# Expert-result scatter from the SBUF result ring to the token-ordered DRAM buffer in the mixture-of-experts stage

A Trainium2 kernel in raw Bass, reviewed for correctness before it was run.

## The reference

~~~python
import numpy as np
import jax
import jax.numpy as jnp
def _softmax(x, axis=-1):
    return jax.nn.softmax(x, axis=axis)
def _gelu(x):
    return jax.nn.gelu(x, approximate=True)
def _silu(x):
    return jax.nn.silu(x)
def _sigmoid(x):
    return jax.nn.sigmoid(x)
def _layernorm(x, axis=-1, eps=1e-05):
    m = jnp.mean(x, axis=axis, keepdims=True)
    v = jnp.var(x, axis=axis, keepdims=True)
    return (x - m) / jnp.sqrt(v + eps)
def _scatter_add(tgt, idx, src, axis=0):
    return tgt.at[idx].add(src)
def _segment_sum(src, seg, n):
    return jax.ops.segment_sum(src, seg, n)
kernel_name = 'mk_hybrid_d1_jaxref_r8_848a8b'
def setup_inputs(seed: int=0):
    np.random.seed(seed)
    _w = jnp.asarray
    def _L0_attn_a_setup():
        import jax, jax.numpy as jnp
        import numpy as np
        N_KV_HEAD = 8
        GROUP_SIZE = 4
        ROPE_BASE = 10000.0
        def _rope(x):
            t, d = (x.shape[-2], x.shape[-1])
            j = jnp.arange(d // 2, dtype=jnp.float32)
            theta = jnp.asarray(ROPE_BASE, jnp.float32) ** (-2.0 * j / d)
            pos = (jnp.arange(t, dtype=jnp.float32) + 1.0)[:, None]
            ang = pos * theta[None, :]
            C = jnp.concatenate([ang, ang], axis=-1)
            x2 = jnp.concatenate([-x[..., d // 2:], x[..., :d // 2]], axis=-1)
            return x * jnp.cos(C) + x2 * jnp.sin(C)
        key = jax.random.key(seed)
        ks = jax.random.split(key, 9)
        b, t, e = (2, 256, 256)
        kv = e // GROUP_SIZE
        s_in = 1.0 / np.sqrt(e)
        return {'x': jax.random.normal(ks[0], (b, t, e), jnp.float32), 'Wq': jax.random.normal(ks[1], (e, e), jnp.float32) * s_in, 'bq': jax.random.normal(ks[2], (e,), jnp.float32) * 0.01, 'Wk': jax.random.normal(ks[3], (kv, e), jnp.float32) * s_in, 'bk': jax.random.normal(ks[4], (kv,), jnp.float32) * 0.01, 'Wv': jax.random.normal(ks[5], (kv, e), jnp.float32) * s_in, 'bv': jax.random.normal(ks[6], (kv,), jnp.float32) * 0.01, 'Wo': jax.random.normal(ks[7], (e, e), jnp.float32) * s_in, 'bo': jax.random.normal(ks[8], (e,), jnp.float32) * 0.01}
    _L0_attn_a_in = _L0_attn_a_setup()
    def _L0_attn_b_setup():
        import jax, jax.numpy as jnp
        import numpy as np
        import math
        EMBED_DIM = 256
        NUM_HEADS = 16
        DEPTH = 12
        HEAD_DIM = EMBED_DIM // NUM_HEADS // 2
        LAMBDA_INIT = 0.8 - 0.6 * math.exp(-0.3 * DEPTH)
        def _diff_attn(query, Wq, Wk, Wv, Wo, lq1, lk1, lq2, lk2, g):
            B, T, E = query.shape
            H, D = (NUM_HEADS, HEAD_DIM)
            S = T
            scaling = D ** (-0.5)
            q = (query @ Wq.T).reshape(B, T, 2 * H, D).transpose(0, 2, 1, 3)
            k = (query @ Wk.T).reshape(B, S, 2 * H, D).transpose(0, 2, 1, 3)
            v = (query @ Wv.T).reshape(B, S, H, 2 * D).transpose(0, 2, 1, 3)
            q = q * scaling
            attn = jnp.einsum('bhtd,bhsd->bhts', q, k)
            attn = jnp.nan_to_num(attn)
            causal = jnp.triu(jnp.full((T, S), -jnp.inf, attn.dtype), k=1)
            attn = jax.nn.softmax(attn + causal, axis=-1)
            lam1 = jnp.exp(jnp.sum(lq1 * lk1))
            lam2 = jnp.exp(jnp.sum(lq2 * lk2))
            lam = lam1 - lam2 + LAMBDA_INIT
            attn = attn.reshape(B, H, 2, T, S)
            attn = attn[:, :, 0] - lam * attn[:, :, 1]
            out = jnp.einsum('bhts,bhsd->bhtd', attn, v)
            rms = jax.lax.rsqrt(jnp.mean(out * out, axis=-1, keepdims=True) + 1e-05)
            out = out * rms * g
            out = out * (1.0 - LAMBDA_INIT)
            out = out.transpose(0, 2, 1, 3).reshape(B, T, H * 2 * D)
            return out @ Wo.T
        key = jax.random.key(seed)
        ks = jax.random.split(key, 9)
        B, T, E = (2, 256, EMBED_DIM)
        s = 1.0 / math.sqrt(E)
        return {'query': jax.random.normal(ks[0], (B, T, E), jnp.float32), 'Wq': jax.random.normal(ks[1], (E, E), jnp.float32) * s, 'Wk': jax.random.normal(ks[2], (E, E), jnp.float32) * s, 'Wv': jax.random.normal(ks[3], (E, E), jnp.float32) * s, 'Wo': jax.random.normal(ks[4], (E, E), jnp.float32) * s, 'lambda_q1': jax.random.normal(ks[5], (HEAD_DIM,), jnp.float32) * 0.1, 'lambda_k1': jax.random.normal(ks[6], (HEAD_DIM,), jnp.float32) * 0.1, 'lambda_q2': jax.random.normal(ks[7], (HEAD_DIM,), jnp.float32) * 0.1, 'lambda_k2': jax.random.normal(ks[8], (HEAD_DIM,), jnp.float32) * 0.1, 'subln_weight': jnp.ones((2 * HEAD_DIM,), jnp.float32)}
    _L0_attn_b_in = _L0_attn_b_setup()
    def _L0_ffn_setup():
        import jax, jax.numpy as jnp
        import numpy as np
        DIM = 256
        INTER = 176
        E = 16
        TOPK = 4
        G = 4
        TOPK_G = 2
        N_SHARED = 2
        SHARED_INTER = N_SHARED * INTER
        ROUTE_SCALE = 1.0
        def _moe_forward(x, Wg, W1, W3, W2, Ws1, Ws3, Ws2):
            B, S, D = x.shape
            xt = x.reshape(-1, D)
            T = xt.shape[0]
            scores = jax.nn.softmax(xt @ Wg.T, axis=-1)
            sg = scores.reshape(T, G, E // G)
            group_scores = sg.max(axis=-1)
            gidx = jax.lax.top_k(group_scores, TOPK_G)[1]
            gmask = jax.nn.one_hot(gidx, G, dtype=jnp.float32).sum(axis=1) > 0
            masked = jnp.where(gmask[:, :, None], sg, -jnp.inf).reshape(T, E)
            topi = jax.lax.top_k(masked, TOPK)[1]
            weights = jnp.take_along_axis(scores, topi, axis=1) * ROUTE_SCALE
            combine = jnp.zeros((T, E), xt.dtype).at[jnp.arange(T)[:, None], topi].add(weights)
            h = jax.nn.silu(jnp.einsum('td,eid->eti', xt, W1)) * jnp.einsum('td,eid->eti', xt, W3)
            expert_out = jnp.einsum('eti,edi->etd', h, W2)
            y = jnp.einsum('etd,te->td', expert_out, combine)
            z = jax.nn.silu(xt @ Ws1.T) * (xt @ Ws3.T) @ Ws2.T
            return (y + z).reshape(B, S, D)
        key = jax.random.key(seed)
        ks = jax.random.split(key, 8)
        s = 0.02
        x = jax.random.normal(ks[0], (1, 256, DIM), dtype=jnp.float32)
        Wg = jax.random.normal(ks[1], (E, DIM), dtype=jnp.float32) * s
        W1 = jax.random.normal(ks[2], (E, INTER, DIM), dtype=jnp.float32) * s
        W3 = jax.random.normal(ks[3], (E, INTER, DIM), dtype=jnp.float32) * s
        W2 = jax.random.normal(ks[4], (E, DIM, INTER), dtype=jnp.float32) * s
        Ws1 = jax.random.normal(ks[5], (SHARED_INTER, DIM), dtype=jnp.float32) * s
        Ws3 = jax.random.normal(ks[6], (SHARED_INTER, DIM), dtype=jnp.float32) * s
        Ws2 = jax.random.normal(ks[7], (DIM, SHARED_INTER), dtype=jnp.float32) * s
        return {'x': x, 'Wg': Wg, 'W1': W1, 'W3': W3, 'W2': W2, 'Ws1': Ws1, 'Ws3': Ws3, 'Ws2': Ws2}
    _L0_ffn_in = _L0_ffn_setup()
    _d = {'L0_attn_a_x': _L0_attn_a_in['x'], 'L0_attn_a_Wq': _L0_attn_a_in['Wq'], 'L0_attn_a_bq': _L0_attn_a_in['bq'], 'L0_attn_a_Wk': _L0_attn_a_in['Wk'], 'L0_attn_a_bk': _L0_attn_a_in['bk'], 'L0_attn_a_Wv': _L0_attn_a_in['Wv'], 'L0_attn_a_bv': _L0_attn_a_in['bv'], 'L0_attn_a_Wo': _L0_attn_a_in['Wo'], 'L0_attn_a_bo': _L0_attn_a_in['bo'], 'L0_attn_b_Wq': _L0_attn_b_in['Wq'], 'L0_attn_b_Wk': _L0_attn_b_in['Wk'], 'L0_attn_b_Wv': _L0_attn_b_in['Wv'], 'L0_attn_b_Wo': _L0_attn_b_in['Wo'], 'L0_attn_b_lambda_q1': _L0_attn_b_in['lambda_q1'], 'L0_attn_b_lambda_k1': _L0_attn_b_in['lambda_k1'], 'L0_attn_b_lambda_q2': _L0_attn_b_in['lambda_q2'], 'L0_attn_b_lambda_k2': _L0_attn_b_in['lambda_k2'], 'L0_attn_b_subln_weight': _L0_attn_b_in['subln_weight'], 'L0_ffn_Wg': _L0_ffn_in['Wg'], 'L0_ffn_W1': _L0_ffn_in['W1'], 'L0_ffn_W3': _L0_ffn_in['W3'], 'L0_ffn_W2': _L0_ffn_in['W2'], 'L0_ffn_Ws1': _L0_ffn_in['Ws1'], 'L0_ffn_Ws3': _L0_ffn_in['Ws3'], 'L0_ffn_Ws2': _L0_ffn_in['Ws2']}
    _x0 = _d['L0_attn_a_x']
    _d['L0_attn_a_x'] = jax.random.normal(jax.random.fold_in(jax.random.key(seed), 1), (4, 512, 256), dtype=_x0.dtype)
    del _x0
    return _d
def reference(L0_attn_a_x, L0_attn_a_Wq, L0_attn_a_bq, L0_attn_a_Wk, L0_attn_a_bk, L0_attn_a_Wv, L0_attn_a_bv, L0_attn_a_Wo, L0_attn_a_bo, L0_attn_b_Wq, L0_attn_b_Wk, L0_attn_b_Wv, L0_attn_b_Wo, L0_attn_b_lambda_q1, L0_attn_b_lambda_k1, L0_attn_b_lambda_q2, L0_attn_b_lambda_k2, L0_attn_b_subln_weight, L0_ffn_Wg, L0_ffn_W1, L0_ffn_W3, L0_ffn_W2, L0_ffn_Ws1, L0_ffn_Ws3, L0_ffn_Ws2):
    def _L0_attn_a_ref(x, Wq, bq, Wk, bk, Wv, bv, Wo, bo):
        import jax, jax.numpy as jnp
        import numpy as np
        N_KV_HEAD = 8
        GROUP_SIZE = 4
        ROPE_BASE = 10000.0
        def _rope(x):
            t, d = (x.shape[-2], x.shape[-1])
            j = jnp.arange(d // 2, dtype=jnp.float32)
            theta = jnp.asarray(ROPE_BASE, jnp.float32) ** (-2.0 * j / d)
            pos = (jnp.arange(t, dtype=jnp.float32) + 1.0)[:, None]
            ang = pos * theta[None, :]
            C = jnp.concatenate([ang, ang], axis=-1)
            x2 = jnp.concatenate([-x[..., d // 2:], x[..., :d // 2]], axis=-1)
            return x * jnp.cos(C) + x2 * jnp.sin(C)
        b, t, e = x.shape
        h, g = (N_KV_HEAD, GROUP_SIZE)
        d = e // (h * g)
        q = x @ Wq.T + bq
        k = x @ Wk.T + bk
        v = x @ Wv.T + bv
        q = q.reshape(b, t, h, g, d).transpose(0, 3, 2, 1, 4)
        k = k.reshape(b, t, h, d).transpose(0, 2, 1, 3)
        v = v.reshape(b, t, h, d).transpose(0, 2, 1, 3)
        q = _rope(q)
        k = _rope(k)
        scale = jnp.asarray(np.sqrt(d), x.dtype)
        att = jnp.einsum('bghqd,bhkd->bghqk', q, k) / scale
        causal = jnp.tril(jnp.ones((t, t), bool))
        att = jnp.where(causal, att, -jnp.inf)
        att = jax.nn.softmax(att, axis=-1)
        y = jnp.einsum('bghqk,bhkd->bghqd', att, v)
        y = y.transpose(0, 3, 2, 1, 4).reshape(b, t, e)
        return y @ Wo.T + bo
    def _L0_attn_b_ref(query, Wq, Wk, Wv, Wo, lambda_q1, lambda_k1, lambda_q2, lambda_k2, subln_weight):
        import jax, jax.numpy as jnp
        import numpy as np
        import math
        EMBED_DIM = 256
        NUM_HEADS = 16
        DEPTH = 12
        HEAD_DIM = EMBED_DIM // NUM_HEADS // 2
        LAMBDA_INIT = 0.8 - 0.6 * math.exp(-0.3 * DEPTH)
        def _diff_attn(query, Wq, Wk, Wv, Wo, lq1, lk1, lq2, lk2, g):
            B, T, E = query.shape
            H, D = (NUM_HEADS, HEAD_DIM)
            S = T
            scaling = D ** (-0.5)
            q = (query @ Wq.T).reshape(B, T, 2 * H, D).transpose(0, 2, 1, 3)
            k = (query @ Wk.T).reshape(B, S, 2 * H, D).transpose(0, 2, 1, 3)
            v = (query @ Wv.T).reshape(B, S, H, 2 * D).transpose(0, 2, 1, 3)
            q = q * scaling
            attn = jnp.einsum('bhtd,bhsd->bhts', q, k)
            attn = jnp.nan_to_num(attn)
            causal = jnp.triu(jnp.full((T, S), -jnp.inf, attn.dtype), k=1)
            attn = jax.nn.softmax(attn + causal, axis=-1)
            lam1 = jnp.exp(jnp.sum(lq1 * lk1))
            lam2 = jnp.exp(jnp.sum(lq2 * lk2))
            lam = lam1 - lam2 + LAMBDA_INIT
            attn = attn.reshape(B, H, 2, T, S)
            attn = attn[:, :, 0] - lam * attn[:, :, 1]
            out = jnp.einsum('bhts,bhsd->bhtd', attn, v)
            rms = jax.lax.rsqrt(jnp.mean(out * out, axis=-1, keepdims=True) + 1e-05)
            out = out * rms * g
            out = out * (1.0 - LAMBDA_INIT)
            out = out.transpose(0, 2, 1, 3).reshape(B, T, H * 2 * D)
            return out @ Wo.T
        return _diff_attn(query, Wq, Wk, Wv, Wo, lambda_q1, lambda_k1, lambda_q2, lambda_k2, subln_weight)
    def _L0_ffn_ref(x, Wg, W1, W3, W2, Ws1, Ws3, Ws2):
        import jax, jax.numpy as jnp
        import numpy as np
        DIM = 256
        INTER = 176
        E = 16
        TOPK = 4
        G = 4
        TOPK_G = 2
        N_SHARED = 2
        SHARED_INTER = N_SHARED * INTER
        ROUTE_SCALE = 1.0
        def _moe_forward(x, Wg, W1, W3, W2, Ws1, Ws3, Ws2):
            B, S, D = x.shape
            xt = x.reshape(-1, D)
            T = xt.shape[0]
            scores = jax.nn.softmax(xt @ Wg.T, axis=-1)
            sg = scores.reshape(T, G, E // G)
            group_scores = sg.max(axis=-1)
            gidx = jax.lax.top_k(group_scores, TOPK_G)[1]
            gmask = jax.nn.one_hot(gidx, G, dtype=jnp.float32).sum(axis=1) > 0
            masked = jnp.where(gmask[:, :, None], sg, -jnp.inf).reshape(T, E)
            topi = jax.lax.top_k(masked, TOPK)[1]
            weights = jnp.take_along_axis(scores, topi, axis=1) * ROUTE_SCALE
            combine = jnp.zeros((T, E), xt.dtype).at[jnp.arange(T)[:, None], topi].add(weights)
            h = jax.nn.silu(jnp.einsum('td,eid->eti', xt, W1)) * jnp.einsum('td,eid->eti', xt, W3)
            expert_out = jnp.einsum('eti,edi->etd', h, W2)
            y = jnp.einsum('etd,te->td', expert_out, combine)
            z = jax.nn.silu(xt @ Ws1.T) * (xt @ Ws3.T) @ Ws2.T
            return (y + z).reshape(B, S, D)
        return _moe_forward(x, Wg, W1, W3, W2, Ws1, Ws3, Ws2)
    x = L0_attn_a_x
    x = x + _L0_attn_a_ref(_layernorm(x, axis=-1), L0_attn_a_Wq, L0_attn_a_bq, L0_attn_a_Wk, L0_attn_a_bk, L0_attn_a_Wv, L0_attn_a_bv, L0_attn_a_Wo, L0_attn_a_bo)
    x = x + _L0_ffn_ref(_layernorm(x, axis=-1), L0_ffn_Wg, L0_ffn_W1, L0_ffn_W3, L0_ffn_W2, L0_ffn_Ws1, L0_ffn_Ws3, L0_ffn_Ws2)
    x = x + _L0_attn_b_ref(_layernorm(x, axis=-1), L0_attn_b_Wq, L0_attn_b_Wk, L0_attn_b_Wv, L0_attn_b_Wo, L0_attn_b_lambda_q1, L0_attn_b_lambda_k1, L0_attn_b_lambda_q2, L0_attn_b_lambda_k2, L0_attn_b_subln_weight)
    x = x + _L0_ffn_ref(_layernorm(x, axis=-1), L0_ffn_Wg, L0_ffn_W1, L0_ffn_W3, L0_ffn_W2, L0_ffn_Ws1, L0_ffn_Ws3, L0_ffn_Ws2)
    return x
_drawn_inputs = setup_inputs
def setup_inputs(seed=0):
    import zlib
    import numpy as np
    out = dict(_drawn_inputs(seed))
    spreads = {'L0_attn_b_subln_weight': (1.0, 0.6)}
    factors = {'L0_attn_a_bq': 8.0,
     'L0_attn_a_bk': 8.0,
     'L0_attn_a_bv': 4.888,
     'L0_attn_a_bo': 5.628,
     'L0_attn_b_lambda_q1': 8.0,
     'L0_attn_b_lambda_k1': 8.0,
     'L0_attn_b_lambda_q2': 38.728,
     'L0_attn_b_lambda_k2': 35.0,
     'L0_ffn_Wg': 8.0,
     'L0_ffn_W1': 8.0,
     'L0_ffn_W3': 8.0,
     'L0_ffn_W2': 8.0,
     'L0_ffn_Ws1': 4.104,
     'L0_ffn_Ws3': 3.665,
     'L0_ffn_Ws2': 4.763}
    for name, (base, spread) in spreads.items():
        noise = np.random.default_rng([zlib.crc32(name.encode()), seed]).standard_normal(out[name].shape)
        drawn = base * np.exp(spread * noise) if base else spread * noise
        out[name] = jnp.asarray(drawn.astype(out[name].dtype))
    for name, factor in factors.items():
        out[name] = (out[name] * factor).astype(out[name].dtype)
    return out
~~~

## The kernel before

This version passed the check below.

Parts that the change does not touch are left out, as marked.

~~~python
from contextlib import ExitStack
import math
import numpy as np
import concourse.bass as bass
from concourse import mybir
F32 = mybir.dt.float32
BF16 = mybir.dt.bfloat16
I32 = mybir.dt.int32
ACT = mybir.ActivationFunctionType
ALU = mybir.AluOpType
X = mybir.AxisListType.X
ds = bass.ds
P = 128
B, T, E = 4, 512, 256
TB = T // P
NT = B * TB
CE = E // P
G = 8
HG = 4
D = 8
KQ = 48
KM = 51
PR = HG // 2
UNITS = 5
SPAIRS = 5
LOOK = 6
BLOCKS = {"a": 3, "b": 4}
SLOT_N = B * G
LAST_S = SLOT_N - LOOK
ONES2 = 1.0 + 16256.0 / 2 ** 23
IN_DMAS = 8 * 16
RINGP = 3
RING = 8
SCALE = float(D) ** -0.5
MASK = -3.0e38
EPS = 1e-5
LAMBDA_INIT = 0.8 - 0.6 * math.exp(-0.3 * 12)
NE, INTER, SHARED = 16, 176, 352
TOPK = 4
TH = NT // 2
NJ = 80
EW = E + 2 * TOPK
ROWS = NT * P * TOPK
PAIRS = NT // 2
KEPT_PAIRS = 6
LOADS = NJ // 8 + 1
XR = 8
EARLY_T = 10
EARLY = 24
assert (ROWS + NE * (P - 1)) // P <= NJ <= P and NJ % XR == 0 and PAIRS == XR
assert EARLY * P <= EARLY_T * P * TOPK - NE * (P - 1)
SCH = [(0, 128), (128, 128), (256, 96)]
M_DMAS = 2 * 16
# ... lines 54 to 62 left out
def build(nc, ins, out):
    ctx = ExitStack()
    with ctx:
        def sb(name, shape, dt=F32):
            return ctx.enter_context(nc.sbuf_tensor(name, shape, dt))
        def sem(name):
            return ctx.enter_context(nc.semaphore(name))
# ... lines 70 to 75 left out
        o_g = o_s + 2 * CE * SHARED + 3 * E
        o_w = o_g + XR * EW
        arena = sb("arena", [P, max(o_p + RING * 1024, o_w + 3 * 512 + 2 * INTER, o_w + 2048)])
        px = arena[:, 0:2048].rearrange("p (i t) -> p i t", i=4)
# ... lines 80 to 87 left out
        ws2 = arena[:, o_g - 3 * E:o_g].rearrange("p (c e) -> p c e", c=3)
        xg = arena[:, o_g:o_w].rearrange("p (q e) -> p q e", q=XR)
        xm = xg[:, :, E:EW].rearrange("p q (a k) -> p q a k", a=2)
        xgT = arena[:, o_w:o_w + 512].rearrange("p (a c t) -> p a c t", a=2, c=CE)
# ... lines 92 to 122 left out
        xnT = xnT2[:, 0]
        yt = xnT2[:, :, :, :].rearrange("p a c t -> p (a c t)").rearrange("p (q e) -> p q e", q=XR)
        c_f = sb("c_f", [P, 128 + 16 + 256 + 16 + NJ + 16 + XR + NT * TOPK + 4])
        c_b = sb("c_b", [P, 128 + 256 + 256 + 256], BF16)
        wqkv = sb("wqkv", [P, CE, 768])
# ... lines 128 to 164 left out
        x_slots = nc.dram_tensor("x_slots", (NJ * P, EW), F32).ap()
        q_d = {s: nc.dram_tensor("q_" + s, (B, 2, 6, P, T), BF16).ap() for s in "ab"}
        k_d = {s: nc.dram_tensor("k_" + s, (B, BLOCKS[s] - 2, 3, P, T), BF16).ap() for s in "ab"}
        y_tok = nc.dram_tensor("y_tok", (ROWS + XR * P, E), F32).ap()
        pair_ps = ctx.enter_context(nc.psum_tensor("pair_ps", [P, RINGP, 2, 512], F32))
        st_ps = pair_ps[:, 0:2].rearrange("p r a c -> p r (a c)")
        s_ps = pair_ps[:, 2]
        o_ps = ctx.enter_context(nc.psum_tensor("o_ps", [P, 512], F32))
        t_ps = ctx.enter_context(nc.psum_tensor("t_ps", [P, 512], F32))
# ... lines 174 to 183 left out
        o += 16
        nowhere = c_f[:, o:o + XR]
        rows_i = c_f[:, o + XR:o + XR + NT * TOPK].rearrange("p (t k) -> p t k", t=NT)
        o += XR + NT * TOPK
        lane, lane_late = c_f[:, o:o + 1], c_f[:, o + 1:o + 2]
        lane_slot = {"f": c_f[:, o + 2:o + 3], "h": c_f[:, o + 3:o + 4]}
# ... lines 190 to 197 left out
        S = {}
# ... lines 199 to 246 left out
                sp.dma_start(qT[r:r + 3, h0:h0 + 8, :], mT[24 * par:24 * par + 24, :]).then_inc(sm("t_m_rows"), 16)
        def sp_stacks(sp, s, m, name):
            b, g = m // G, m % G
            for par in range(2):
                lo, h0 = 64 * par, 8 * par + 2 * (g % 4)
                q = q_d[s][b, g // 4].rearrange("a (d h) t -> (a d) (h t)", h=16)
                sp.dma_start(qT[lo:lo + KQ, 2 * g:2 * g + 2, :].rearrange("p r t -> p (r t)"),
                             q[:, h0 * T:(h0 + 2) * T]).then_inc(sm(name), 16)
                if s == "b":
                    k, dst, w = k_d[s][b, g // 4], kT[lo:lo + KQ, 2 * g:2 * g + 2, :], 2
                else:
                    k, dst, w, h0 = k_d[s][b, 0], kT[lo:lo + KQ, g:g + 1, :], 1, 8 * par + g
                k = k.rearrange("a (d h) t -> (a d) (h t)", h=16)[:, h0 * T:(h0 + w) * T]
                dst = dst.rearrange("p r t -> p (r t)")
                for r, rows in ((0, 24), (24, 16), (40, 8)):
                    sp.dma_start(dst[r:r + rows], k[0:rows]).then_inc(sm(name), 16)
        def sp_store_parts(sp, s, b):
            n = BLOCKS[s]
            for i in range(n):
                sp.wait_ge(sm(s + "_lo"), n * b + i + 1)
                if i % 2 == 0:
                    q = q_d[s][b, i // 2].rearrange("a p t -> p a t")
                    for part, a, m in ((0, 0, 3), (1, 3, 2), (2, 5, 1)):
                        sp.dma_start(q[:, a:a + m], parts[:, i, part].unsqueeze(1).to_broadcast([P, m, T]))\
                            .then_inc(sm(f"kept{i}"), 16)
                else:
                    sp.dma_start(k_d[s][b, i // 2].rearrange("a p t -> p a t"), parts[:, i]).then_inc(sm(f"kept{i}"), 16)
        def sp_attn(sp, s):
            sp_store_parts(sp, s, 0)
            sp.wait_ge(sm("k_ones"), 1 + ahead(s, 1))
            sp.wait_ge(sm("kept0"), kept(s, 0, 1))
            sp.wait_ge(sm("kept1"), kept(s, 1, 1))
            for m in range(G):
                if m >= 2:
                    sp.wait_ge(sm(f"in{m % 2}"), IN_DMAS * (m // 2 + ahead(s, SLOT_N // 2)))
                if m == 3:
                    sp_store_parts(sp, s, 1)
                if m == 4:
                    for i in range(2, BLOCKS[s]):
                        sp.wait_ge(sm(f"kept{i}"), kept(s, i, 1))
                if m == 5:
                    sp_store_parts(sp, s, 2)
                sp_stacks(sp, s, m, f"in{m % 2}")
            sp_move_maxima(sp, s, 0)
            sp_store_parts(sp, s, 3)
            for i in range(BLOCKS[s]):
                sp.wait_ge(sm(f"kept{i}"), kept(s, i, B))
            for n in range(SLOT_N - G):
                if n % 4 == 3:
                    sp_move_maxima(sp, s, (n + 1) // 4)
                sp.wait_ge(sm("t_st_done"), 5 * n + 5 + ahead(s, UNITS * SLOT_N))
                sp_stacks(sp, s, n + G, f"in{n % 2}")
                if s == "a" and n < NJ // 4:
                    sp.dma_start(x_slots[n * 4 * P:(n + 1) * 4 * P, :].rearrange("(a p) e -> p a e", p=P),
                                 zero.unsqueeze(1).to_broadcast([P, 4, EW])).then_inc(sm("slots_clear"), 16)
            sp_move_maxima(sp, s, 2 * B - 1)
        def sp_ffn_weights(sp, f, attn):
            sp.wait_ge(sm(attn + "_norm_done"), B * G)
            n = f + "_w"
            sp.dma_start(ws13[:, 0], ins["ws1"].rearrange("(c p) n -> p c n", p=P)).then_inc(sm(n), 16)
            sp.dma_start(ws13[:, 1], ins["ws3"].rearrange("(c p) n -> p c n", p=P)).then_inc(sm(n), 16)
            sp.dma_start(ws2[:, 0:2], ins["ws2"][0:256, :].rearrange("(c p) n -> p c n", p=P)).then_inc(sm(n), 16)
            sp.dma_start(ws2[0:96, 2], ins["ws2"][256:352, :]).then_inc(sm(n), 16)
            for c in range(CE):
                sp.dma_start(w13[:, c], ins["w13"][c * P:(c + 1) * P]).then_inc(sm(n + "e"), 16)
                sp.dma_start(w2[:, c], ins["w2"][:, c * P:(c + 1) * P, :].rearrange("e p d -> p e d"))\
                    .then_inc(sm(n + "e"), 16)
        def sp_ffn_slots(sp, f):
            def load(row, q):
                sp.dma_start(xg[:, q, :], x_slots[ds(row, P), :]).then_inc(sm(f"load{q}"), 16)
            def row_of(j):
                return sp.value_load(first_row[0:1, j:j + 1], min_val=0, max_val=(NJ - 1) * P)
            sp.wait_ge(sm("e_order"), 1 + past(f, 1))
            sp.wait_ge(sm("scat0"), 16 * EARLY_T * TOPK * (1 + past(f, 1)))
            for j in range(NJ):
                if j >= XR:
                    sp.wait_ge(sm("e_x_tr"), j - XR + 1 + past(f, NJ))
                    sp.wait_ge(sm("e_dest"), (j - XR) // 4 + 1 + past(f, NJ // 4))
                if j == EARLY:
                    sp.wait_ge(sm("scat1"), 16 * (NT - EARLY_T) * TOPK * (1 + past(f, 1)))
                load(row_of(j), j % XR)
        def sp_ffn_back(sp, f):
            for q in range(XR):
                sp.wait_ge(sm(f"store{q}"), 16 * (NJ // XR) * (1 + past(f, 1)))
            rows = y_tok[0:ROWS, :].rearrange("(t p k) e -> p t (k e)", p=P, k=TOPK)
            for n in range(PAIRS):
                if n >= KEPT_PAIRS:
                    sp.wait_ge(sm(f + "_x"), 2 * (n - KEPT_PAIRS) + 2)
                sp.dma_start(back[n % KEPT_PAIRS].rearrange("p t k e -> p t (k e)"), rows[:, 2 * n:2 * n + 2, :])\
                    .then_inc(sm(f"load{n}"), 16)
        @block.sync
        def _(sp):
            sp.dma_start(x_sb[:, 0:4, :], x_d[:, 0:4, :]).then_inc(sm("x_in0"), 16)
            sp.dma_start(c_f[:], ins["c_f"]).then_inc(sm("consts"), 16)
            for i in range(1, B):
                sp.dma_start(x_sb[:, 4 * i:4 * i + 4, :], x_d[:, 4 * i:4 * i + 4, :]).then_inc(sm(f"x_in{i}"), 16)
            sp.dma_start(y_flat[:, 0:896], ins["c_b"]).then_inc(sm("to_cast"), 16)
            sp_attn_weights(sp, "a")
            sp.dma_start(wg[:], ins["wg"].rearrange("(c p) n -> p c n", p=P)).then_inc(sm("g_w"), 16)
            sp.wait_ge(sm("zeroed"), 1)
            sp_attn(sp, "a")
            sp_ffn_weights(sp, "f", "a")
            sp.wait_ge(sm("a_out_x"), NT)
            sp_attn_weights(sp, "b")
            sp.dma_start(wo[:], ins["b_wo"].rearrange("(c p) n -> p c n", p=P)).then_inc(sm("b_w"), 16)
            sp_ffn_slots(sp, "f")
            sp_ffn_back(sp, "f")
            sp_attn(sp, "b")
            sp_ffn_weights(sp, "h", "b")
            sp_ffn_slots(sp, "h")
            sp_ffn_back(sp, "h")
            for b in range(B):
                sp.wait_ge(sm("h_x"), (b + 1) * TB)
                sp.dma_start(out_d[:, b * TB:(b + 1) * TB, :], x_sb[:, b * TB:(b + 1) * TB, :]).then_inc(sm("stored"), 16)
            sp.wait_ge(sm("stored"), 16 * B)
        def pool_rotated(pool, b):
            def add(i):
                pool.wait_ge(sm("a_t2"), 3 * b + i + 1)
                pool.tensor_tensor(px[:, i], px[:, i], pswap[:, i], ALU.add).then_inc(sm("a_sum"), 1)
            def rest(i):
                pool.wait_ge(sm("a_hi"), 3 * b + i + 1)
                pool.tensor_tensor(pswap[:, i], px[:, i], parts[:, i, 0], ALU.subtract).then_inc(sm("a_r"), 1)
            def low(i):
                pool.wait_ge(sm("a_mid"), 3 * b + i + 1)
                pool.tensor_tensor(parts[:, i, 2], pswap[:, i], parts[:, i, 1], ALU.subtract).then_inc(sm("a_lo"), 1)
            add(0)
            add(1)
            rest(0)
            add(2)
            rest(1)
            low(0)
            rest(2)
            low(1)
            low(2)
        def pool_parts(pool, b, i):
            j = BLOCKS["b"] * b + i
            ch = Chain(pool, sm("parts_chain"), j)
            pool.wait_ge(sm("b_rest"), j + 1)
            ch(pool.tensor_copy(parts[:, i, 1], px[:, i]))
            pool.tensor_tensor(parts[:, i, 2], px[:, i], parts[:, i, 1], ALU.subtract).then_inc(sm("b_lo"), 1)
        def pool_m_split(pool, s, hp):
            ch = Chain(pool, sm("m_chain"), hp * 3 + ahead(s, 3 * 2 * B))
            m = nm[:, hp % 2].rearrange("p t (a r) -> p t a r", a=2)
            rest = nr[:, 0].rearrange("p t (a r) -> p t a r", a=2)
            pool.wait_ge(sm("t_m_done"), hp + 1 + ahead(s, 2 * B))
            ch(pool.tensor_copy(ms[:, :, :, 0, :], m))
            ch(pool.tensor_tensor(rest, m, ms[:, :, :, 0, :], ALU.subtract))
            ch(pool.tensor_copy(ms[:, :, :, 1, :], rest))
            pool.tensor_tensor(ms[:, :, :, 2, :], rest, ms[:, :, :, 1, :], ALU.subtract).then_inc(sm("t_m_split"), 1)
        def pool_causal(pool, s, n, u):
            pool.wait_ge(sm("t_exp_done"), 5 * n + u + 1 + ahead(s, UNITS * SLOT_N))
            p = p_ring[:, (5 * n + u) % RING, :]
            if u < 2:
                p, pattern = p.rearrange("p (a c) -> p a c", a=2)[:, :, 0:P], [[0, 2], [1, P]]
            elif u < 4:
                p = p.rearrange("p (a j c) -> p a j c", a=2, j=4)[:, :, 0:2, :]
                pattern = [[0, 2], [0, 2], [1, P]]
            else:
                p, pattern = p.rearrange("p (a c) -> p a c", a=4)[:, :, 0:P], [[0, 4], [1, P]]
            pool.affine_select(p, p, pattern, ALU.is_ge, 0.0, base=0, channel_multiplier=-1)\
                .then_inc(sm("t_masked"), 1)
        def pool_combine(pool, n):
            b, g = n // G, n % G
            pool.wait_ge(sm("b_norm_done"), n + 1)
            o5 = otmp[:, n % 2].rearrange("p (t h a) c -> p t h a c", t=TB, a=2)
            yv = y_sb[:, b * TB:(b + 1) * TB, 32 * g:32 * g + 32]
            pool.tensor_tensor(yv.rearrange("p t (h c) -> p t h c", h=2), o5[:, :, :, 0, :], o5[:, :, :, 1, :],
                               ALU.add).then_inc(sm("b_comb"), 1)
            pool.wait_ge(sm("b_comb"), n + 1)
            pool.tensor_tensor(osq[:, n % 2], yv, yv, ALU.mult).then_inc(sm("b_sq"), 1)
        def pool_attn(pool, s):
            pool.memset(arena2[:, 16 * T // 2:], ONES2).then_inc(sm("k_ones"), 1)
            for b in range(B):
                if s == "a":
                    pool_rotated(pool, b)
                    if b == B - 1:
                        pool_m_split(pool, s, 0)
                    continue
                if b == B - 1:
                    pool_m_split(pool, s, 0)
                for i in range(BLOCKS[s]):
                    pool_parts(pool, b, i)
            for n in range(SLOT_N):
                for u in range(UNITS):
                    if u == 2 and n % 4 == 2 and n < LAST_S + 1:
                        pool_m_split(pool, s, (n + 5) // 4)
                    pool_causal(pool, s, n, u)
                if s == "b" and n > 0:
                    pool_combine(pool, n - 1)
            if s == "b":
                pool_combine(pool, SLOT_N - 1)
        def pool_ffn(pool, f):
            def scatter(n):
                t, k = n // TOPK, n % TOPK
                pool.indirect_dma_start(x_slots, bass.IndirectOffsetOnAxis(ap=slot_i[:, t, k:k + 1], axis=0),
                                        y_sb[:, t, :], None).then_inc(sm("scat0" if t < EARLY_T else "scat1"), 16)
            def result_out(j):
                pool.wait_ge(sm("e_dest"), j // 4 + 1 + past(f, NJ // 4))
                pool.wait_ge(sm("e_y_ev"), j + 1 + past(f, NJ))
                pool.indirect_dma_start(y_tok, bass.IndirectOffsetOnAxis(ap=dest[:, j:j + 1], axis=0),
                                        yt[:, j % XR, :], None).then_inc(sm(f"store{j % XR}"), 16)
            pool.wait_ge(sm("e_slots"), 1 + past(f, 2))
            pool.wait_ge(sm("slots_clear"), 16 * (NJ // 4))
            for n in range(TH * TOPK):
                scatter(n)
            pool.wait_ge(sm("e_slots"), 2 + past(f, 2))
            n = EARLY_T * TOPK + 4
            for i in range(TH * TOPK, n):
                scatter(i)
            for j in range(NJ):
                result_out(j)
                more = 2 if j < 8 else 1
                for i in range(n, min(n + more, NT * TOPK)):
                    scatter(i)
                n += more
        @block.gpsimd
        def _(pool):
            pool.memset(zero, 0.0).then_inc(sm("zeroed"), 1)
            pool.memset(v_all[:, :, :, D:D + 1], 1.0).then_inc(sm("a_ones"), 1)
            pool.wait_ge(sm("a_ones"), 1)
            pool_attn(pool, "a")
            pool_ffn(pool, "f")
            vo = v_all.rearrange("p g t (h c) -> p g t h c", h=2)
            pool.memset(vo[:, :, :, :, 16:17], 1.0).then_inc(sm("b_ones"), 1)
            pool.wait_ge(sm("b_ones"), 1)
            pool_attn(pool, "b")
            pool_ffn(pool, "h")
        def act_tile_T(act, s, b, u):
            t = TB * b + u
            act.wait_ge(sm(s + "_xt"), t + 1)
            if u == 0 and b >= 2:
                act.wait_ge(sm("a_v" if s == "a" else "b_pj"), TB * (b - 1))
            act.activation(xnT2[:, b % 2, :, u * P:(u + 1) * P],
                           (t_ps if u % 2 == 0 else o_ps)[:, 0:256].rearrange("p (c t) -> p c t", c=CE),
                           ACT.Copy).then_inc(sm(s + "_xnT"), 1)
        def act_v(act, b, u):
            t = TB * b + u
            act.wait_ge(sm("b_v"), t + 1)
            ps = pair_ps[:, 0, u % 2, 0:256].rearrange("p (g h c) -> p g h c", g=G, h=2)
            act.activation(v_all[:, :, t, 0:16], ps[:, :, 0, :], ACT.Copy)
            act.activation(v_all[:, :, t, 17:33], ps[:, :, 1, :], ACT.Copy).then_inc(sm("b_v_done"), 1)
        def act_high(act, b, i):
            act.wait_ge(sm("a_sum"), 3 * b + i + 1)
            if b > 0:
                act.wait_ge(sm(f"kept{i}"), kept("a", i, b))
            act.activation(parts[:, i, 0], px[:, i], ACT.Copy).then_inc(sm("a_hi"), 1)
        def act_middle(act, b, i):
            act.wait_ge(sm("a_r"), 3 * b + i + 1)
            act.activation(parts[:, i, 1], pswap[:, i], ACT.Copy).then_inc(sm("a_mid"), 1)
        def act_block(act, b, i):
            j = BLOCKS["b"] * b + i
            act.wait_ge(sm("b_pj"), j + 1)
            if b > 0:
                act.wait_ge(sm(f"kept{i}"), kept("b", i, b))
            act.activation(parts[:, i, 0], pair_ps[:, 0, i % 2], ACT.Copy).then_inc(sm("b_hi"), 1)
        def act_std(act, k, a, c):
            act.wait_ge(sm("var"), k)
            act.activation(nw[:, 0, a:c], nw[:, 1, a:c], ACT.Sqrt).then_inc(sm("std"), 1)
        def act_weights(act):
            act.dma_start(wqkv[:, :, 0:448], ins["a_wqkv"].rearrange("(c p) n -> p c n", p=P)).then_inc(sm("a_w"), 16)
            act.dma_start(px_b[:], ins["a_bqk"]).then_inc(sm("a_w"), 16)
            act.dma_start(bv[:], ins["a_bv"].partition_broadcast(P)).then_inc(sm("a_w"), 16)
            act.dma_start(rot, ins["rot"].rearrange("p (a t) -> p a t", a=2)).then_inc(sm("a_w"), 16)
        def act_proj_a(act):
            act_std(act, 1, 0, TB)
            for u in range(TB):
                act_tile_T(act, "a", 0, u)
            act_std(act, 2, TB, 2 * TB)
            for b in range(B):
                act_high(act, b, 0)
                act_high(act, b, 1)
                act_middle(act, b, 0)
                act_high(act, b, 2)
                if b + 1 < B:
                    act_tile_T(act, "a", b + 1, 0)
                    act_tile_T(act, "a", b + 1, 1)
                act_middle(act, b, 1)
                if b + 1 < B:
                    act_tile_T(act, "a", b + 1, 2)
                    act_tile_T(act, "a", b + 1, 3)
                act_middle(act, b, 2)
                if b + 2 < B:
                    act_std(act, b + 3, TB * (b + 2), TB * (b + 3))
        def act_proj_b(act):
            act_std(act, 6, 0, TB)
            for b in range(B):
                act_tile_T(act, "b", b, 0)
                act_tile_T(act, "b", b, 1)
                for u in range(2):
                    act_v(act, b, u)
                    act_tile_T(act, "b", b, u + 2)
                act_v(act, b, 2)
                act_v(act, b, 3)
                if b + 1 < B:
                    act_std(act, 7 + b, TB * (b + 1), TB * (b + 2))
                for i in range(BLOCKS["b"]):
                    act_block(act, b, i)
            act.wait_ge(sm("b_lam"), 1)
            act.activation(lam[:, 2:4], lam[:, 0:2], ACT.Exp).then_inc(sm("b_lam_exp"), 1)
        def act_ot(act, s, n):
            act.wait_ge(sm("t_p_free"), 5 * n + 5 + ahead(s, UNITS * SLOT_N))
            act.activation(oT_sb[:], o_ps[:], ACT.Copy).then_inc(sm("t_ot_evac"), 1)
        def act_slot(act, s, n):
            for u in range(UNITS):
                U = 5 * n + u
                if u == 2 and n > 0:
                    act_ot(act, s, n - 1)
                act.wait_ge(sm("t_st_done"), U + 1 + ahead(s, UNITS * SLOT_N))
                if U >= RING:
                    act.wait_ge(sm("t_p_free"), U + 1 - RING + ahead(s, UNITS * SLOT_N))
                act.activation(p_ring[:, U % RING, :], pair_ps[:, pair_at("T", n, u)].rearrange("p a c -> p (a c)"),
                               ACT.Exp, scale=SCALE).then_inc(sm("t_exp_done"), 1)
        def act_attn(act, s):
            if s == "a":
                act_proj_a(act)
            else:
                act_proj_b(act)
            for n in range(SLOT_N):
                act_slot(act, s, n)
            act_ot(act, s, SLOT_N - 1)
        def act_out(act, s):
            if s == "b":
                act.wait_ge(sm("b_ms"), 1)
                act.activation(ss[:], ss[:], ACT.Sqrt).then_inc(sm("b_ms_std"), 1)
            for t in range(NT):
                act.wait_ge(sm(s + "_yt"), t + 1)
                if t >= 4:
                    act.wait_ge(sm(s + "_po"), t - 3)
                act.activation(xnT[:, :, t % 4 * P:t % 4 * P + P],
                               (t_ps if t % 2 == 0 else o_ps)[:, 0:256].rearrange("p (c t) -> p c t", c=CE),
                               ACT.Copy).then_inc(sm(s + "_yT"), 1)
        def act_ffn(act, f):
            act_std(act, 5 if f == "f" else 10, 0, NT)
            def exponentials(hf):
                act.wait_ge(sm("e_sx"), hf + 1 + past(f, 2))
                act.activation(sc[:, hf], sx[:], ACT.Exp).then_inc(sm("e_sexp"), 1)
            for t in range(NT):
                src = t_ps if t % 2 == 0 else o_ps
                act.wait_ge(sm("e_xt"), t + 1 + past(f, NT))
                act.activation(xnT_all[:, :, t * P:(t + 1) * P], src[:, 0:256].rearrange("p (c t) -> p c t", c=CE),
                               ACT.Copy).then_inc(sm("e_xnT"), 1)
                if t == TH + 2:
                    exponentials(0)
            exponentials(1)
            for k in range(3 * B):
                act.wait_ge(sm("e_h"), k + 1 + past(f, 3 * B))
                act.wait_ge(sm(f + "_sil_free"), k + 1)
                m = SCH[k % 3][1]
                act.activation(sil[0:m, k % 2, :], st_ps[0:m, k % 2, 0:512], ACT.Silu).then_inc(sm("e_sil"), 1)
            def tile_in(j, q):
                act.wait_ge(sm("e_x_tr"), j + 1 + past(f, NJ))
                act.activation(xgT[:, q % 2], (t_ps if q % 2 == 0 else o_ps)[:, 0:256].rearrange("p (c t) -> p c t", c=CE),
                               ACT.Copy).then_inc(sm("e_x_ev"), 1)
            def silu(j, q):
                act.wait_ge(sm("e_h1"), j + 1 + past(f, NJ))
                act.activation(gate[:, q % 2, :], s_ps[:, q % 2, 0:INTER], ACT.Silu).then_inc(sm("e_gate"), 1)
            tile_in(0, 0)
            tile_in(1, 1)
            silu(0, 0)
            for j in range(NJ):
                if j + 2 < NJ:
                    tile_in(j + 2, j + 2)
                if j + 1 < NJ:
                    silu(j + 1, j + 1)
        @block.scalar
        def _(act):
            act_weights(act)
            act_attn(act, "a")
            act_out(act, "a")
            act_ffn(act, "f")
            act_attn(act, "b")
            act_out(act, "b")
            act_ffn(act, "h")
        straight = {}
        def straight_chain(dve):
            if "dve" not in straight:
                straight["dve"] = Chain(dve, sm("straight"))
            return straight["dve"]
        def dve_stats(dve, section, t):
            n = NT * section + t
            dve.bn_stats(bst[:, n % 2, :], x_sb[:, t, :]).then_inc(sm("st_chain"), 1)
            dve.wait_ge(sm("st_chain"), n + 1)
            dve.bn_aggr(mv[:, t, :], bst[:, n % 2, :]).then_inc(sm("stats"), 1)
        def dve_rstd(dve, k, section, a, c):
            ch = straight_chain(dve)
            dve.wait_ge(sm("stats"), NT * section + c)
            dve.tensor_scalar(nw[:, 1, a:c], mv[:, a:c, 1], EPS, None, ALU.add).then_inc(sm("var"), 1)
            dve.wait_ge(sm("std"), k)
            ch(dve.reciprocal(nw[:, 2, a:c], nw[:, 0, a:c]))
            ch(dve.tensor_tensor(nw[:, 3, a:c], nw[:, 2, a:c], nw[:, 2, a:c], ALU.mult))
            ch(dve.tensor_tensor(nw[:, 3, a:c], nw[:, 3, a:c], nw[:, 1, a:c], ALU.mult))
            ch(dve.tensor_scalar(nw[:, 3, a:c], nw[:, 3, a:c], -0.5, 1.5, ALU.mult, ALU.add))
            ch(dve.tensor_tensor(rstd[:, a:c], nw[:, 2, a:c], nw[:, 3, a:c], ALU.mult))
        def dve_ln(dve, s, t):
            if t >= TB:
                dve.wait_ge(sm(s + "_xt"), t - TB + 1)
            dve.tensor_scalar(xn[:, t % TB, :], x_sb[:, t, :], mv[:, t, 0:1], rstd[:, t:t + 1],
                              ALU.subtract, ALU.mult).then_inc(sm(s + "_xn"), 1)
        def dve_rope(dve, b, i):
            j = 3 * b + i
            dve.wait_ge(sm("a_main"), j + 1)
# ... lines 648 to 859 left out
        def dve_ffn(dve, f):
# ... lines 861 to 1002 left out
            def result(j):
                dve.wait_ge(sm("e_y_mm"), j + 1 + past(f, NJ))
                if j >= XR:
                    dve.wait_ge(sm(f"store{j % XR}"), 16 * (j // XR + past(f, NJ // XR)))
                dve.tensor_copy(yt[:, j % XR, :], st_ps[:, j % 2, 512:512 + E]).then_inc(sm("e_y_ev"), 1)
            def where(i, piece):
                q = 4 * i % XR
                n = where_n
                if piece == 0:
                    for j in range(4 * i, 4 * i + 4):
                        dve.wait_ge(sm(f"load{j % XR}"), 16 * (j // XR + 1 + past(f, LOADS)))
                    ch(dve.tensor_tensor(where_k[:], xm[:, q:q + 4, 0, :],
                                         slot_id[:, 4 * i:4 * i + 4].unsqueeze(2).to_broadcast([P, 4, TOPK]), ALU.is_equal))
# ... lines 1016 to 1321 left out
        def pe_ffn(pe, f):
# ... lines 1323 to 1391 left out
            def turn_in(j, q):
                pe.wait_ge(sm(f"load{j % XR}"), 16 * (j // XR + 1 + past(f, LOADS)))
                for c in range(CE):
                    mm = pe.transpose((t_ps if q % 2 == 0 else o_ps)[:, c * P:(c + 1) * P],
                                      xg[:, j % XR, c * P:(c + 1) * P], ident_f)
                mm.then_inc(sm("e_x_tr"), 1)
            def expert(j):
# ... lines 1399 to 1441 left out
def constants():
# ... lines 1443 to 1449 left out
    c_f = np.concatenate([
        np.eye(P),
        np.tile((i4[None, :] < i4[:, None]).reshape(1, -1), (P, 1)),
        np.tile((i16[None, :] < i16[:, None]).reshape(1, -1), (P, 1)),
        np.tile(np.concatenate([np.arange(16) * P, np.arange(NJ), i16])[None, :], (P, 1)),
        ROWS + 1 + P * np.arange(XR)[None, :] + r[:, None],
        TOPK * (P * np.arange(NT)[None, :, None] + r[:, None, None]).repeat(TOPK, 2).reshape(P, -1)
        + np.tile(i4 + 1, NT)[None, :],
# ... lines 1458 to 1468 left out
def kernel(L0_attn_a_x, L0_attn_a_Wq, L0_attn_a_bq, L0_attn_a_Wk, L0_attn_a_bk, L0_attn_a_Wv, L0_attn_a_bv,
# ... lines 1470 to 1497 left out
    ins = {k: nc.dram_tensor("in_" + k, v.shape, mybir.dt.from_np(v.dtype), kind="ExternalInput").ap()
           for k, v in arrays.items()}
    out = nc.dram_tensor("out_0", (B, T, E), F32, kind="ExternalOutput").ap()
# ... lines 1501 to 1504 left out
~~~

## The change

Each of the 80 expert tiles leaves 128 result rows in the `yt` ring. An indirect DMA from the Pool queue sends each row to its (token, choice) place in `y_tok`, with padding lanes going to spare rows after `ROWS`. The DMA now carries `compute_op=ALU.add`, so a row is added to its destination in flight instead of replacing it. The sync engine later loads `y_tok` back in token order for the weighted sum over the four choices, in both FFN layers.

~~~diff
--- before.py
+++ after.py
@@ -443,9 +443,9 @@
             def result_out(j):
                 pool.wait_ge(sm("e_dest"), j // 4 + 1 + past(f, NJ // 4))
                 pool.wait_ge(sm("e_y_ev"), j + 1 + past(f, NJ))
                 pool.indirect_dma_start(y_tok, bass.IndirectOffsetOnAxis(ap=dest[:, j:j + 1], axis=0),
-                                        yt[:, j % XR, :], None).then_inc(sm(f"store{j % XR}"), 16)
+                                        yt[:, j % XR, :], None, compute_op=ALU.add).then_inc(sm(f"store{j % XR}"), 16)
             pool.wait_ge(sm("e_slots"), 1 + past(f, 2))
             pool.wait_ge(sm("slots_clear"), 16 * (NJ // 4))
             for n in range(TH * TOPK):
                 scatter(n)
~~~

## The check

The check is the build for the chip, then a run in the instruction-level simulator with its race detector on. The run must end, and the outputs must be finite and agree with the reference within bounds. The ways it can end:

A. it passes
B. a data race: two accesses to the same memory (SBUF, PSUM or DRAM) that nothing orders, a PSUM bank conflict among them
C. a semaphore race: a wait that different increments can meet, or an increment or clear that is not ordered with a wait and can change what the wait sees
D. deadlock or hang: instructions wait on each other for ever, whether the build finds the cycle, the simulator stops, or the run times out
E. NaN or inf turns up in an output or on the way
F. wrong values: finite, but they differ from the reference by more than the check allows
G. a read of memory that was never written or still holds another tile's data, or an access out of bounds
H. the build refuses the kernel: no space, an operand or instruction that the hardware rules do not allow, or a check of the builder such as low-precision accumulation
I. the chip stops the program with an error

## The review, before the run

**1. Old contents of `y_tok` (least trust).** With `compute_op=ALU.add` the DMA reads its destination, adds and writes back, so `y_tok` must hold zeros before the first store of each FFN.

- It is declared as `nc.dram_tensor("y_tok", (ROWS + XR * P, E), F32)`, 8192 + 1024 = 9216 rows, with no input data behind it.
- The visible code touches it in two places only: the scatter in `result_out` and the load in `sp_ffn_back`.
- The clear in `sp_attn` (`slots_clear`, 20 DMAs of 4·P rows from `zero`) covers `x_slots` alone.
- The plain scatter needed no clear, because each of the 8192 real rows is written once per FFN. The omitted lines are unchanged, so they have no reason to hold one.

The first store of layer "f", j = 0, therefore adds 128 rows to never-written DRAM. The simulator fills such memory with NaN, so NaN + y is NaN.

All 8192 real rows become NaN. `sp_ffn_back` loads them into `back`, the combine puts them into `x_sb`, and layernorm, attention "b", the second FFN and `out_d` inherit them.

**2. The second layer.** Suppose DRAM began as zeros. Layer "f" would then be right. Layer "h" scatters into the same rows with nothing clearing them between, so each row would hold y_f + y_h. That is finite and wrong. No starting content makes both layers right.

**3. Overlap between accumulating DMAs.** The Trainium skill's DMA page ("DMA: Bandwidth & Descriptors") warns that an accumulate loses updates when another access to the same bytes is in flight, and that indices repeated in one DMA do not sum.

- Real rows are unique per (token, choice), so DMAs in flight together are disjoint there.
- Padding is 80·128 − 8192 = 2048 lanes per FFN. They go to `nowhere`, P·q + r past `ROWS`, distinct per lane and per ring place q.
- Tiles j and j+8 share spare rows. DVE waits `store{j % XR}` for 16·(j // 8 + 1 + past(f, NJ // XR)) before it writes `yt` for tile j+8, and Pool waits `e_y_ev`, so the earlier DMA has completed.
- The earlier plain writes had the same footprint and passed the race detector. A detector that treats the added read by whole tensor is a small risk.

**4. `yt` ring.** DVE writes slot j % 8 after `store{j % XR}` and Pool reads it after `e_y_ev >= j + 1`. This is unchanged and safe.

**5. `dest`.** Pool waits `e_dest >= j // 4 + 1`, giving 20 groups for 80 tiles. This is unchanged.

**6. Semaphore counts.** Each store still adds 16. Each `store{q}` gets 10 stores per FFN, 160, which matches `16 * (NJ // XR) * (1 + past(f, 1))` in `sp_ffn_back`. No new wait exists, so no deadlock arises.

**7. `y_tok` reuse between layers.** The loads in `sp_ffn_back` for "f" feed the combine and the residual, and everything in "h" depends on that. Stores of "h" come after those loads, as before.

**8. Build rules.** Accumulate during DMA is allowed only from GpSimd, and this DMA is on Pool. Source and destination are both F32, so there is no cast. Rows are 256 contiguous elements, below the 2048 limit of the inline adder. A refusal is unlikely.

**9. Numerics.** The fp32 add would be exact onto zero; rounding is not the concern.

The remaining doubt is how the simulator reports it. It could name the NaN, refuse the accumulate's read as uninitialised, or, if internal DRAM starts at zero, end in wrong values from the second layer. NaN fill makes the first the likeliest.

Chances: A 2%, B 6%, C 1%, D 1%, E 57%, F 15%, G 14%, H 3%, I 1%.

Forecast: E.

## The result

The version produced NaN or inf.

~~~text
NonfiniteError: y_tok has 262144 nan elements, 100%
~~~

## Why

**The fault.** The changed call in `result_out` now ends `yt[:, j % XR, :], None, compute_op=ALU.add)`. The DMA adds each result row to what `y_tok` already holds, where before it replaced it.

The destination is `y_tok = nc.dram_tensor("y_tok", (ROWS + XR * P, E), F32).ap()`, a scratch tensor with no initial data. No printed line clears it. The clear in `sp_attn`, counted by `slots_clear`, writes `x_slots` only. The earlier version needed no clear, because a plain store gives every real row its value before it is read.

**Order of events in the first FFN ("f").**

1. Never-written memory holds NaN in the simulator, so all of `y_tok` starts as NaN.
2. Pool issues 80 accumulating scatters. Each is meant to add 128 finite rows to that NaN, and such a sum is NaN.
3. `sp_ffn_back` waits for every `store{q}` to reach 160. The semaphores are complete, so the load goes ahead in correct order.
4. The load reads `rows[:, 2 * n:2 * n + 2, :]`, where `rows` views `y_tok[0:ROWS, :]` as (p, t, k·e).

**The number in the message.** One such load reads 128 partitions × 2 tiles × 4 choices × 256 columns = 262144 elements, and the message says `262144 nan elements, 100%`. One scatter covers 128 × 256 = 32768 elements, and all of `y_tok` has 9216 × 256 = 2359296, so neither fits.

The spare region, 1024 × 256, also has 262144 elements, but no printed access reads it as a block. The count therefore points to a pair load as the place of detection. The fault was done earlier, by the scatters.

**Repair.** Removing `compute_op=ALU.add` gives back the version before, which passed the check, and the diff has no other line. A plain store overwrites the old bytes, so this cures the cause and does not merely silence the check. The waits on `e_dest`, `e_y_ev` and `store{j % XR}` are the same in both versions and have nothing to do with the fault.

If an accumulating store were wanted, rows 0 to `ROWS` would have to be zeroed before the first scatter of each FFN, with a wait in between, and for "h" only after the loads of "f" are done (not run). One clear at kernel start would remove these NaN and leave "h" adding to the sums of "f". It would only move the failure to wrong values (not run).

**Not settled.** The message names neither the instruction nor the pair. `n = 0` of "f" is issued first, so it is the likely one, but that is inference. It does not show whether the simulator added to NaN or left the rows unwritten in this mode; since the plain store passed, the added argument is the cause either way. It is not shown whether NaN in the spare rows, which no printed load reads, would be reported if only the real rows were cleared.

## On a chip

Yes, it would do harm: by the Trainium skill's "DMA: Bandwidth & Descriptors", an accumulating DMA reads its destination and writes the sum back, so the first layer would add to whatever bytes the DRAM held. Even if those bytes were zero, the code shows the second layer scattering into the same rows without a clear, which would give finite wrong results. What a chip's scratch DRAM holds at the start is not shown.

## The review in hindsight

The review named the cause and the right letter. The deciding step was to ask what `y_tok` holds before the first store, and to check that the only visible clear of DRAM, `slots_clear`, "covers `x_slots` alone". It then followed the NaN through the 8192 real rows into the load of `sp_ffn_back`, where the element count places the detection.

The second-layer argument was also sound: with zeroed DRAM the rows would hold y_f + y_h, so no initial content rescues the change.

One detail goes further than the run. The review carries the NaN on through `back`, `x_sb` and `out_d`, while the message names `y_tok` with exactly one pair load's 262144 elements, so the run appears to have been stopped at the load. Multiplying out the shape of `rows[:, 2 * n:2 * n + 2, :]` would have given that number beforehand. This does not affect the forecast.

## What to carry to other kernels

When a store changes from overwrite to accumulate, its destination becomes an input: find the line that initialises it, and the wait that orders that line before the first add. Then check every reuse of the buffer, since a second layer or trip adds to the first one's result unless something clears it in between. Correct semaphore counts say nothing about this. When a tool gives an element count, compare it with the sizes of the accesses to find which one reported.
